# A change to a kernel

A Trainium2 kernel in raw Bass. Each change is traced through the code before it is run; then its result is given, and at the end why.

## The inputs

From the reference program:

~~~python
kernel_name = 'mk_gnn_resnorm_d2_gnn_r8_7d9b43'
_drawn_inputs = setup_inputs
def setup_inputs(seed: int=0):
    np.random.seed(seed)
    _w = jnp.asarray
    def _rec_inputs():
        import jax
        import jax.numpy as jnp
        _gk = jax.random.key(seed)
        x = 0.0001712 + 1 * jax.random.normal(jax.random.fold_in(_gk, 1), (12500, 16), jnp.float32)
        src = jax.random.randint(jax.random.fold_in(_gk, 2), (400000,), 0, 12500, jnp.int32)
        dst = jax.random.randint(jax.random.fold_in(_gk, 3), (400000,), 0, 12500, jnp.int32)
        _o = jnp.argsort(dst, stable=True)
        src = src[_o]
        dst = dst[_o]
        return (x, src, dst)
    x, src, dst = _rec_inputs()
    def _L0_gnn_setup():
        import jax, jax.numpy as jnp
        import numpy as np
        STALK_DIM = 16
        N_NODES = 6250
        N_EDGES = 50000
        HIDDEN = 64
        key = jax.random.key(seed)
        k1, k2, k3, k4 = jax.random.split(key, 4)
        d = STALK_DIM
        x = jax.random.normal(k1, (N_NODES, d), dtype=jnp.float32)
        edge_index = jax.random.randint(k2, (2, N_EDGES), 0, N_NODES, dtype=jnp.int64)
        W1 = jax.random.normal(k3, (HIDDEN, 2 * d), dtype=jnp.float32) * (1.0 / np.sqrt(2 * d))
        b1 = jnp.zeros((HIDDEN,), dtype=jnp.float32)
        W2 = jax.random.normal(k4, (d, HIDDEN), dtype=jnp.float32) * (1.0 / np.sqrt(HIDDEN))
        b2 = jnp.zeros((d,), dtype=jnp.float32)
        return {'x': x, 'edge_index': edge_index, 'W1': W1, 'b1': b1, 'W2': W2, 'b2': b2}
    _L0_gnn_all = _L0_gnn_setup()
    _L0_gnn_in = {k: v for k, v in _L0_gnn_all.items() if k in ('W1', 'b1', 'W2', 'b2')}
    del _L0_gnn_all
    def _L1_gnn_setup():
        import jax, jax.numpy as jnp
        import numpy as np
        key = jax.random.key(seed)
        k1, k2, k3, k4 = jax.random.split(key, 4)
        N, E, D = (12500, 400000, 16)
        x = jax.random.normal(k1, (N, D), dtype=jnp.float32)
        edge_index = jax.random.randint(k2, (2, E), 0, N, dtype=jnp.int64)
        s = 1.0 / np.sqrt(D)
        W1 = jax.random.normal(k3, (D, 16), dtype=jnp.float32) * s
        b1 = jnp.zeros((16,), dtype=jnp.float32)
        W2 = jax.random.normal(k4, (16, 16), dtype=jnp.float32) * s
        b2 = jnp.zeros((16,), dtype=jnp.float32)
        return {'x': x, 'edge_index': edge_index, 'W1': W1, 'b1': b1, 'W2': W2, 'b2': b2}
    _L1_gnn_all = _L1_gnn_setup()
    _L1_gnn_in = {k: v for k, v in _L1_gnn_all.items() if k in ('W1', 'b1', 'W2', 'b2')}
    del _L1_gnn_all
    return {'x': x, 'src': src, 'dst': dst, 'L0_gnn_W1': _L0_gnn_in['W1'], 'L0_gnn_b1': _L0_gnn_in['b1'], 'L0_gnn_W2': _L0_gnn_in['W2'], 'L0_gnn_b2': _L0_gnn_in['b2'], 'L1_gnn_W1': _L1_gnn_in['W1'], 'L1_gnn_b1': _L1_gnn_in['b1'], 'L1_gnn_W2': _L1_gnn_in['W2'], 'L1_gnn_b2': _L1_gnn_in['b2']}
def setup_inputs(seed=0):
    import zlib
    import numpy as np
    out = dict(_drawn_inputs(seed))
    spreads = {'L0_gnn_b1': (0.0, 0.8),
     'L0_gnn_b2': (0.0, 0.53),
     'L1_gnn_b1': (0.0, 0.1),
     'L1_gnn_b2': (0.0, 0.1)}
    factors = {}
    for name, (base, spread) in spreads.items():
        noise = np.random.default_rng([zlib.crc32(name.encode()), seed]).standard_normal(out[name].shape)
        drawn = base * np.exp(spread * noise) if base else spread * noise
        out[name] = jnp.asarray(drawn.astype(out[name].dtype))
    for name, factor in factors.items():
        out[name] = (out[name] * factor).astype(out[name].dtype)
    return out
~~~

## The kernel

This version passes the check below. Parts that the changes do not touch are left out, as marked.

~~~python
import math
import numpy as np
import concourse.bass as bass
import concourse.mybir as mybir
from contextlib import ExitStack
def ceil_div(a, b):
    return -(-a // b)
def gnn_kernel(nc, x, src, dst, mlp_w1, mlp_b1, mlp_w2, mlp_b2, gcn_w1, gcn_b1, gcn_w2, gcn_b2, out):
    F32, I32, BF16, U8 = mybir.dt.float32, mybir.dt.int32, mybir.dt.bfloat16, mybir.dt.uint8
    ALU, ACT, AX = mybir.AluOpType, mybir.ActivationFunctionType, mybir.AxisListType
    P = 128
    N, D = x.shape
# ... lines 13 to 16 left out
    NW = NB // 2
# ... lines 18 to 22 left out
    BANK = 512
# ... lines 24 to 26 left out
    CH = 8
    CPR = WID // CH
# ... lines 29 to 31 left out
    NST = 488
    assert NST * P >= (E + (CH - 1) * ROWS) // CH + ROWS * (NW - 1) + (P - 1) * NW
    LW = 512
    NONE = LW * P
    ZERO = NST * P
    FAR = 1 << 20
    BAD = (1 << 22) - 1
    G = NST // 2
# ... lines 40 to 44 left out
    HALF = NB // 2
# ... lines 46 to 53 left out
    XW = 3 * D
    RW = 3 * D + 2
    ctx = ExitStack()
    with ctx:
        ctx.enter_context(nc.allow_non_contiguous_dma(reason="small transposed weights"))
        def sb(name, shape, dt=F32, of=None):
            return (of or ctx).enter_context(nc.sbuf_tensor(name, shape, dt))
        def sem(name):
            return ctx.enter_context(nc.semaphore(name))
        def dram(name, shape, dt=F32):
            return nc.dram_tensor(name, shape, dt, kind="Internal").ap()
        dst_samples = dram("dst_samples", [P, BLOCKS])
        dst_blocks = dram("dst_blocks", [P * BLOCKS, BLOCK])
        key_rows = dram("key_rows", [EP, P])
        chunk_keys = dram("chunk_keys", [P * CPR, CH])
        dst_wide = dram("dst_wide", [P, WID], BF16)
        xd_rows = dram("xd_rows", [P * CPR, CH * XW])
        src_list = dram("src_list", [NONE, 1])
        dst_list = dram("dst_list", [NONE, 1])
# ... lines 73 to 79 stand in the diff
        before = sb("before", [P, P])
        first = sb("first", [P, P])
# ... lines 82 to 86 left out
        b1c = sb("b1c", [P, 1])
# ... lines 88 to 98 left out
        src_idx = sb("src_idx", [P, LW], I32)
        dst_idx = sb("dst_idx", [P, LW], I32)
# ... lines 101 to 141 left out
        pb = ExitStack()
# ... lines 143 to 170 left out
        tots = sb("tots", [P, 2, NW], of=pb)
        sts_i = sb("sts_i", [P, 2, NW], I32, of=pb)
        sts = sb("sts", [P, 2, NW + 1], of=pb)
        sts_end = sb("sts_end", [P, 2, NW + 1], of=pb)
        lead = sb("lead", [P, 2, NW + 1], of=pb)
        cums = sb("cums", [P, NW], of=pb)
        shift = sb("shift", [P, 1], of=pb)
        at_src = sb("at_src", [P, NW], of=pb)
# ... lines 179 to 185 stand in the diff
        pad_c = sb("pad_c", [P, 1], of=pb)
        put_pad = sb("put_pad", [P, 1], I32, of=pb)
        val_pad = sb("val_pad", [P, 1], of=pb)
        lists = sb("lists", [P, 2, LW], of=pb)
        list_keep = sb("list_keep", [P, 2, LW], of=pb)
# ... lines 191 to 222 left out
        xs_buf = [sb(f"xs_buf{k}", [P, 2, CH, XW], of=pe_) for k in range(4)]
# ... lines 224 to 229 left out
        hid = sb("hid", [P, 4, BANK], of=pe_)
        refl = [sb(f"refl{k}", [P, 2 * CH, 2, D], of=pe_) for k in range(4)]
# ... lines 232 to 234 left out
        whole = [sb(f"whole{k}", [P, 2 * CH, 2, D], of=pe_) for k in range(2)]
# ... lines 236 to 240 left out
        msg_out = [sb(f"msg_out{k}", [P, 2, 2 * CH, RW], BF16, of=pe_) for k in range(2)]
        rel_st = [sb(f"rel_st{k}", [P, 2 * CH, 2], BF16, of=pe_) for k in range(2)]
        pe_.close()
        pf = ExitStack()
        ctx.enter_context(pf)
        got = [sb(f"got{k}", [P, 2, CH * RW], BF16, of=pf) for k in range(4)]
        lane_hot2 = [sb(f"lane_hotb{k}", [P, 2 * CH, 2 * P], BF16, of=pf) for k in range(2)]
        rel_neg2 = sb("rel_negb", [P, FAR_TILES2], of=pf)
        apart2 = sb("apartb", [P, FAR_TILES2, 2 * P], BF16, of=pf)
# ... lines 250 to 256 stand in the diff
        agg = sb("agg", [P, NB, D], of=pf)
        tmp = sb("tmp", [P, NB, D], of=pf)
        node_xt = sb("node_xt", [P, NG * P], of=pf)
        pf.close()
        ps = ctx.enter_context(nc.psum_tensor("ps", [P, 8 * BANK], F32))
# ... lines 262 to 282 left out
        ps_val = [ps[:, k * BANK:k * BANK + CH * 3 * D].rearrange("p (t c) -> p t c", c=3 * D) for k in range(4)]
# ... lines 284 to 301 left out
        list_zeroed, lists_cleared, none_cleared = sem("list_zeroed"), sem("lists_cleared"), sem("none_cleared")
# ... lines 303 to 319 left out
        xd_got = [sem(f"xd_got{k}") for k in range(4)]
# ... lines 321 to 324 left out
        ph_ready, hid_ready = sem("ph_ready"), sem("hid_ready")
        pv_ready, refl_ready = sem("pv_ready"), sem("refl_ready")
        lhot_ready, msgs_ready, group_done = sem("lhot_ready"), sem("msgs_ready"), sem("group_done")
        msgs_cleared, rest_ready, rel_copied, pieces_copied = sem("msgs_cleared"), sem("rest_ready"), sem("rel_copied"), sem("pieces_copied")
        pacc_ready, acc_added = sem("pacc_ready"), sem("acc_added")
        msg_stored = [sem(f"msg_stored{k}") for k in range(2)]
        got_rows = [sem(f"got_rows{k}") for k in range(4)]
        lhot2_ready = [sem(f"lhot2_ready{l}") for l in range(3)]
        pacc2_ready = [sem(f"pacc2_ready{l}") for l in range(3)]
# ... lines 334 to 338 left out
        val_copied = [sem(f"val_copied{l}") for l in range(2)]
        val_stored = [[sem(f"val_stored{l}_{k}") for k in range(2)] for l in range(2)]
        parts_ready = [sem(f"parts_ready{l}") for l in range(3)]
        nt_in, nt_ready, nt_copied, nh_ready = sem("nt_in"), sem("nt_ready"), sem("nt_copied"), sem("nh_ready")
        key_copied = sem("key_copied")
        xs_used = sem("xs_used")
        neg_ready, apart_ready, far_ready = sem("neg_ready"), sem("apart_ready"), sem("far_ready")
# ... lines 346 to 352 left out
        def later(i, q, n):
            return not isinstance(i, int) or i * 4 + q >= n
# ... lines 355 to 357 left out
        flat = "a b -> (a b)"
        key_v = key_rows.rearrange(flat).rearrange("(p t) -> p t", p=P)
        dst_wide_v = dst_wide.rearrange(flat)
# ... lines 361 to 367 stand in the diff
        N_WEIGHTS = 3 * 4 + 2 + 2 + 2 + 2 + 2 * PER
        MARKS = 2 * NW + 1
        LAST = G // 4 - 1
        p3_done = sem("p3_done")
# ... lines 372 to 374 left out
        def _(sp):
# ... lines 376 to 384 left out
            sp.dma_start(key_v, key_f[:, :]).then_inc(keys_stored, 16)
# ... lines 386 to 394 stand in the diff
            sp.dma_start(dst_wide, dst_perm[:, :, :].rearrange("p j e -> p (j e)")).then_inc(sorted_stored, 16)
            sp.wait_ge(marks_put, 16 * MARKS)
            for l, of in enumerate((src_list, dst_list)):
# ... lines 398 to 400 left out
            def load_wide(row, e):
                sp.dma_start(dw_in[e][:, :], dst_wide_v[bass.ds(row * WID, WID)].partition_broadcast(P)).then_inc(dw_got[e], 16)
# ... lines 403 to 418 left out
            sp.dma_start(turn8_v, turned_8[:, :, :]).then_inc(wide_stored, 16)
# ... lines 420 to 459 stand in the diff
            sp.wait_ge(out_stored, 32)
        @block.gpsimd
        def _(pool):
# ... lines 463 to 486 left out
            def gather(into, table, index):
                return pool.indirect_dma_start(out=into, out_offset=None, in_=table,
                                               in_offset=bass.IndirectOffsetOnAxis(index, 0))
            pool.wait_ge(blocks_stored, 32)
            for s in range(PROBES):
                pool.wait_ge(probe_ready, s + 1)
                for h in range(HALF):
                    at = s % 2 * HALF + h
                    gather(found[:, h, :], dst_samples if s < 2 else dst_blocks, probe_i[:, at:at + 1]).then_inc(found_got, 16)
# ... lines 496 to 499 left out
            for c in range(COLS):
                gather(keys[0][:, c * P:(c + 1) * P], key_rows, seg_idx[:, c:c + 1]).then_inc(seg_got, 16)
            def mark(into, at, value):
                pool.indirect_dma_start(out=into, out_offset=bass.IndirectOffsetOnAxis(at, 0), in_=value, in_offset=None,
                                        bounds_check=NONE - 1, oob_is_err=False).then_inc(marks_put, 16)
            pool.wait_ge(lists_cleared, 32)
# ... lines 506 to 512 stand in the diff
            for s in range(NST):
                if s % 4 == 0:
                    pool.wait_ge(rowx_copied, 2 + s // 4)
                gather(src_key[:, s * CH:(s + 1) * CH], chunk_keys, src_idx[:, s:s + 1]).then_inc(keys_got, 16)
# ... lines 517 to 546 stand in the diff
            w1_t = mlp_w1.rearrange("o f -> f o")
# ... lines 548 to 574 left out
            def root(n):
                act.wait_ge(sqrt_in, n)
# ... lines 577 to 582 stand in the diff
                at = act.value_load(row_at[0:1, bass.ds(row, 1)], min_val=0, max_val=NW * 12 * D)
                act.activation(row_tab[e][:, :], parts[:, bass.ds(at, 12 * D)], ACT.Copy).then_inc(rtab_ready, 1)
            def copy_row(i, e, more=True, warm=True):
# ... lines 586 to 613 left out
            def tables(i, q):
                for h in range(2):
                    at = act.value_load(wide_at[0:1, 0, bass.ds(i * 8 + (2 * q + h), 1)], min_val=0, max_val=NW * 12 * D)
                    last = act.activation(wide_tab[q % 2][:, h, :], parts[:, bass.ds(at, 12 * D)], ACT.Copy)
                last.then_inc(wtab_ready, 1)
            def put_x(i, q):
                s = q % 4
                act.wait_ge(px_ready, i * 4 + (q + 1))
                act.wait_ge(xd_got[s], i * 32 + (32 * (q // 4) + 32))
                pair = pair_x[q % 2][:, :, :].rearrange("p h (t c) -> p h t c", c=2 * D)
                act.activation(pair[:, :, :, 0:D], ps_x[:, :, :, 0:D], ACT.Copy)
                act.activation(xs_buf[s][:, :, :, 2 * D:3 * D], ps_x[:, :, :, D:2 * D], ACT.Copy)
                act.activation(pair[:, :, :, D:2 * D], xs_buf[s][:, :, :, 0:D], ACT.Copy).then_inc(x_ready, 1)
            def copy_rel(i, q):
                if later(i, q, 2):
# ... lines 629 to 637 stand in the diff
                for t in range(FAR_TILES):
                    last = act.activation(apart[:, t, :], iota_b[:, :], ACT.Abs, bias=rel_neg[:, t:t + 1])
                last.then_inc(apart_ready, 1)
                act.wait_ge(apart_ready, i * 4 + (q + 1))
                if later(i, q, 2):
                    act.wait_ge(pacc_ready, i * 4 + (q - 1))
                act.activation(lane_hot[q % 2][:, NEAR:, :], apart[:, :, :], ACT.Relu, scale=-1.0,
                               bias=ones[:, 0:1]).then_inc(far_ready, 1)
            def copy_pieces(i, q):
                s = q % 2
# ... lines 648 to 693 stand in the diff
                for q in range(4):
# ... lines 695 to 702 stand in the diff
            def far_hots2(l, i, q):
                act.activation(rel_neg2[:, :], dst_key[:, bass.ds(i * (8 * CH) + (2 * CH * q + NEAR2), FAR_TILES2), 0], ACT.Copy,
                               scale=-1.0).then_inc(neg2_ready, 1)
                act.wait_ge(neg2_ready, i * 4 + (l * G + q + 1))
                if l > 0 or later(i, q, 1):
                    act.wait_ge(far2_ready, i * 4 + (l * G + q))
                for t in range(FAR_TILES2):
                    last = act.activation(apart2[:, t, :], iota_b[:, :], ACT.Abs, bias=rel_neg2[:, t:t + 1])
                last.then_inc(apart2_ready, 1)
                act.wait_ge(apart2_ready, i * 4 + (l * G + q + 1))
                if later(i, q, 2):
                    act.wait_ge(pacc2_ready[l], i * 8 + (2 * q - 2))
# ... lines 715 to 721 stand in the diff
                               ACT.Copy).then_inc(key_copied, 1)
            act.wait_ge(pacc_ready, G)
            for q in range(4):
                copy_keys(0, q)
                act.wait_ge(key_copied, q + 1)
                far_hots2(0, 0, q)
            with act.Fori(1, G // 4) as i:
                for q in range(4):
                    copy_keys(i, q)
                    act.wait_ge(key_copied, i * 4 + (q + 1))
                    far_hots2(0, i, q)
            root(3)
            for l in range(2):
# ... lines 735 to 740 left out
                def tables2(i, q):
                    for h in range(2):
                        at = act.value_load(wide_at[0:1, 1, bass.ds(i * 8 + (2 * q + h), 1)], min_val=0, max_val=NW * 6 * D)
                        last = act.activation(wide_tab2[q % 2][:, h, :], parts[:, bass.ds(at, 6 * D)], ACT.Copy)
                    last.then_inc(wtab2_ready[l], 1)
                def copy_vals(i, q, ahead=True, warm=True):
                    for h in range(2):
                        act.wait_ge(pval_ready[l], i * 8 + (2 * q + h + 1))
# ... lines 749 to 756 stand in the diff
                    copy_vals(0, q, warm=q >= 2)
                with act.Fori(1, LAST) as i:
# ... lines 759 to 771 left out
        def _(pe):
# ... lines 773 to 848 left out
            def expand(i, q):
                s = q % 2
                pe.wait_ge(whot_ready, i * 4 + (q + 1))
                pe.wait_ge(wtab_ready, i * 4 + (q + 1))
                for h in range(2):
                    for t in range(CH):
                        for half in range(2):
                            for part in range(3):
                                at = (half * 3 + part) * 2 * D
                                e = (h * CH + t) * P
                                last = mm(ps_x[:, h, t, :], wide_hot[s][:, half, e:e + P], wide_tab[s][:, h, at:at + 2 * D],
                                          start=half == part == 0, stop=half == 1 and part == 2)
                last.then_inc(px_ready, 1)
            def collect(i, q):
                s = q % 2
                pe.wait_ge(msgs_ready, i * 4 + (q + 1))
                pe.wait_ge(pieces_copied, i * 4 + (q + 1))
# ... lines 866 to 869 left out
                for h in range(2):
                    for t in range(CH):
                        for half in range(2):
                            last = mm(ps_acc[h][:, half * 3 * D:(half + 1) * 3 * D],
# ... lines 874 to 886 stand in the diff
                for c in range(4):
# ... lines 888 to 897 stand in the diff
                for h in range(2):
                    pe.wait_ge(hid_ready, i * 8 + (2 * q + h + 1))
                    for t in range(CH):
                        at = (2 * h + t // 4) * P
# ... lines 902 to 907 stand in the diff
                for q in range(4):
                    turn(i, q)
            for q in range(4):
                turn(LAST, q, ahead=q < 3)
            for q in range(1, 4):
                collect(LAST, q)
# ... lines 914 to 920 stand in the diff
                        if warm:
# ... lines 922 to 928 stand in the diff
                        last.then_inc(pacc2_ready[l], 1)
                for q in range(4):
                    add_group(0, q, warm=q >= 2)
                with pe.Fori(1, G // 4) as i:
# ... lines 933 to 935 left out
            for l in (1, 2):
# ... lines 937 to 946 left out
                def expand_vals(i, q, warm=True):
# ... lines 948 to 950 left out
                    for h in range(2):
                        if warm:
                            pe.wait_ge(val_copied[l - 1], i * 8 + (2 * q + h - 3))
# ... lines 954 to 966 left out
        def _(dve):
# ... lines 968 to 970 left out
            def step(ins):
                done[0] += 1
                ins.then_inc(dve_done, 1)
                dve.wait_ge(dve_done, base[0] + done[0])
# ... lines 975 to 1002 left out
            def one_hots(e, col):
# ... lines 1004 to 1008 left out
                v.tensor_tensor(hot_hi[e][:, :, :], hi.to_broadcast([P, NB, T]), iota_lo[:, 0:NB, :], ALU.is_equal).then_inc(hot_ready, 1)
# ... lines 1010 to 1130 left out
            v.memset(list_keep[:, :, :], 0.0).then_inc(list_zeroed, 1)
# ... lines 1132 to 1236 left out
            step(v.tensor_tensor(small[0][:, 0:NW], small[0][:, 0:NW], tots[:, 1, :], ALU.subtract))
            step(v.tensor_tensor(small[0][:, 0:NW], lead[:, 1, 0:NW], small[0][:, 0:NW], ALU.subtract))
            step(v.tensor_tensor(small[0][:, 0:NW], small[0][:, 0:NW], row_hot[:, :], ALU.mult))
            step(v.tensor_reduce(shift[:, :], small[0][:, 0:NW], AX.X, ALU.add))
# ... lines 1241 to 1256 stand in the diff
            v.tensor_tensor(put_pad[:, :], pad_c[:, :], small[2][:, 0:1], ALU.add)
            v.memset(val_pad[:, :], float(ZERO + 1)).then_inc(marks_ready, 1)
# ... lines 1259 to 1261 left out
            for c in range(LW // P):
                last = v.tensor_scalar(iota_w[:, c * P:(c + 1) * P], iota_f[:, :], float(c * P), None, ALU.add)
            step(last)
            for l in range(2):
# ... lines 1266 to 1271 stand in the diff
            for l in range(2):
                last = v.tensor_tensor_scan(list_val[:, l, :], list_keep[:, l, :], lists[:, l, :], 0.0, ALU.mult, ALU.add)
# ... lines 1274 to 1293 left out
            for l, (to, top) in enumerate(((src_idx, P * CPR - 1), (dst_idx, ZERO + P - 1))):
                last = v.tensor_scalar(to[:, :].rearrange("p (r c) -> p c r", c=LW // P),
                                       ps_list[l].rearrange("p (c r) -> p c r", r=P), -1.0, float(top), ALU.add, ALU.min)
# ... lines 1297 to 1303 stand in the diff
            v.memset(xd_out[1][:, :, :], 0.0).then_inc(xd_cleared, 1)
            def row_hots(i, e, warm=True):
                dve.wait_ge(dw_got[e], i * 16 + 16)
                if warm:
# ... lines 1308 to 1320 left out
            dve.wait_ge(keys_got, 16 * NST)
# ... lines 1322 to 1329 left out
            v.tensor_tensor(src_rel[:, 0:n].rearrange("p (s c) -> p s c", c=CH), half_i[:, :].rearrange("p (s c) -> p s c", c=CH),
                            wide_base[:, 0:NST].unsqueeze(2).to_broadcast([P, NST, CH]), ALU.subtract).then_inc(rel_ready, 1)
# ... lines 1332 to 1352 left out
            def acc_at(i, q, h, kind):
                return dve.value_load(wide_at[0:1, kind, bass.ds(i * 8 + (2 * q + h), 1)], min_val=0, max_val=NW * 6 * D)
# ... lines 1355 to 1360 left out
            def lane_hots(i, q, piece):
                s, at = q % 2, slice(piece * 4, min(piece * 4 + 4, NEAR))
# ... lines 1363 to 1373 left out
            def turn(i, q, ahead=True, begins=True):
                s, p = q % 2, (q - 1) % 2
                ends, sums = later(i, q, 1), later(i, q, 3)
# ... lines 1377 to 1382 left out
                def put(ins):
                    done[0] += 1
                    ins.then_inc(dve_done, 1)
                    return done[0]
                def need(n):
                    dve.wait_ge(dve_done, base[0] + n)
                if sums:
                    at = [acc_at(i, q - 3, h, 1) for h in range(2)]
                if ahead:
                    wide_hot_half(i, q + 2, 0)
                if sums:
                    sums_of(i, q - 3, 0, at)
                if ahead:
                    wide_hot_half(i, q + 2, 1)
                if sums:
                    sums_of(i, q - 3, 1, at)
                if ends:
                    dve.wait_ge(xs_used, i * 4 + q)
# ... lines 1401 to 1430 left out
                if ends:
                    need(b4)
                    if later(i, q, 3):
                        dve.wait_ge(pieces_copied, i * 4 + (q - 2))
                    v.tensor_tensor(whole[p][:, :, :, :], mb, pb_, ALU.subtract).then_inc(group_done, 1)
                    lane_hots(i, q - 1, 1)
                if begins:
                    need(a7)
                    v.tensor_tensor(mirr[s][:, :, ::-1, :], xw, pa_, ALU.subtract).then_inc(xs_used, 1)
                if ends:
                    dve.wait_ge(group_done, i * 4 + q)
                    v.tensor_tensor(low[p][:, :, :, :], whole[p][:, :, :, :], top_half(whole[p]), ALU.subtract).then_inc(rest_ready, 1)
# ... lines 1443 to 1449 stand in the diff
                last = v.memset(msg_out[k][:, :, :, :], 0.0)
# ... lines 1451 to 1467 left out
            turn(LAST, 4, ahead=False, begins=False)
            for q in range(2, 4):
                dve.wait_ge(pacc_ready, LAST * 4 + (q + 1))
                for h in range(2):
# ... lines 1472 to 1481 stand in the diff
                    if l == 0:
                        dve.wait_ge(key_copied, i * 4 + (q + 1))
                    if warm > 1:
                        dve.wait_ge(pacc2_ready[l], i * 8 + (2 * q - 2))
                    cuts = [0, 5, 9, NEAR2]
                    if warm > 0:
                        at = [acc_at(i, q - 1, h, 2) for h in range(2)]
                    for k in range(3):
                        t = slice(cuts[k], cuts[k + 1])
                        last = lanes(lane_hot2[s][:, t, :], rel[:, t, :], t.stop - t.start)
                        if k < 2 and warm > 0:
                            dve.wait_ge(pacc2_ready[l], i * 8 + (2 * q + k - 1))
                            add_at(i, q - 1, k, at[k], ps_sum[(q - 1) % 2 * 2 + k], acc2_added[l])
                    last.then_inc(lhot2_ready[l], 1)
                for q in range(4):
                    turn(0, q, warm=q)
                with dve.Fori(1, G // 4) as i:
                    for q in range(4):
                        turn(i, q)
                for h in range(2):
                    dve.wait_ge(pacc2_ready[l], LAST * 8 + (7 + h))
                    add_sums(LAST, 3, h, ps_sum[2 + h], acc2_added[l], 2)
                dve.wait_ge(acc2_added[l], 2 * G)
# ... lines 1505 to 1519 left out
            step(v.tensor_tensor(agg[:, :, :], agg[:, :, :], per_node(dis), ALU.mult))
# ... lines 1521 to 1526 stand in the diff
            for l in (1, 2):
# ... lines 1528 to 1544 left out
                dve.wait_ge(pval_ready[l - 1], 2 * G)
                dve.wait_ge(val_copied[l - 1], 2 * G)
# ... lines 1547 to 1574 left out
~~~

## The check

Each version is built for the chip and then run in the instruction-level simulator with its race detector on. The run must end, and the outputs must be finite and agree with the reference within bounds. A version can fail by a data race, a semaphore race, a deadlock, NaN or inf, wrong values, a read of memory that it has not written, or a refusal by the build. The simulator fills memory that was never written with NaN and refuses most reads of bytes that still belong to an earlier tile.

## Change 1, to the kernel above

~~~diff
--- before.py
+++ after.py
@@ -73,7 +73,6 @@
         src_wide = dram("src_wide", [LW, CH * P], BF16)
         src_byte = dram("src_byte", [LW, CH * P], U8)
         msg_rows = dram("msg_rows", [ZERO + P, CH * RW], BF16)
-        val_rows = dram("val_rows", [ZERO + P, CH * 3 * D], BF16)
         ident = sb("ident", [P, P])
         ident_b = sb("ident_b", [P, P], BF16)
         ones = sb("ones", [P, P])
@@ -179,7 +178,6 @@
         at_dst = sb("at_dst", [P, NW], of=pb)
         none_at = sb("none_at", [P, NW], of=pb)
         put_src = sb("put_src", [P, NW], I32, of=pb)
-        put_dst = sb("put_dst", [P, NW], I32, of=pb)
         val_src = sb("val_src", [P, NW], of=pb)
         val_dst = sb("val_dst", [P, NW], of=pb)
         pad_f = sb("pad_f", [P, NW + 1], of=pb)
@@ -250,7 +248,7 @@
         sw_in2 = [sb(f"sw_inb{k}", [P, 2 * CH * P], U8, of=pf) for k in range(4)]
         wide_hot2 = [sb(f"wide_hotb{k}", [P, 2, 2 * CH * P], BF16, of=pf) for k in range(2)]
         wide_tab2 = [sb(f"wide_tabb{k}", [P, 2, 6 * D], BF16, of=pf) for k in range(2)]
-        val_out = [sb(f"val_out{k}", [P, 2, CH, 3 * D], BF16, of=pf) for k in range(2)]
+        val_out = [sb(f"val_out{k}", [P, 2, CH, RW], BF16, of=pf) for k in range(2)]
         node_h = sb("node_h", [P, NBP, D], of=pf)
         node_t = sb("node_t", [P, NB, D], of=pf)
         rest_t = sb("rest_t", [P, NB, D], of=pf)
@@ -361,7 +359,6 @@
         src_wide_v = src_wide.rearrange(flat)
         xd_v = xd_rows.rearrange(flat).rearrange("(s e c) -> e s c", e=P, c=COLS * XW)
         msg_v = msg_rows[0:ZERO, :].rearrange("(s p) c -> p s c", p=P)
-        val_v = val_rows[0:ZERO, :].rearrange("(s p) c -> p s c", p=P)
         turn_v = src_wide_v.rearrange("(t k p) -> k t p", k=P, p=P)
         src_byte_v = src_byte.rearrange(flat)
         turn8_v = src_byte_v.rearrange("(t k p) -> k t p", k=P, p=P)
@@ -386,9 +383,6 @@
             sp.wait_ge(list_zeroed, 1)
             for to in (src_list, dst_list):
                 sp.dma_start(to.rearrange("(p c) o -> p (c o)", p=P), list_keep[:, 0, :]).then_inc(lists_cleared, 16)
-            zero_b = list_keep[:, :, :].rearrange("p l c -> p (l c)").bitcast(BF16)
-            sp.dma_start(msg_rows[ZERO:ZERO + P, :], zero_b[:, 0:CH * RW]).then_inc(none_cleared, 16)
-            sp.dma_start(val_rows[ZERO:ZERO + P, :], zero_b[:, 0:CH * 3 * D]).then_inc(none_cleared, 16)
             sp.wait_ge(sorted_ready, 1)
             sp.dma_start(chunk_keys.rearrange("(p c) k -> p (c k)", p=P), sorted_keys[:, :]).then_inc(sorted_stored, 16)
             sp.wait_ge(sorted_ready, 2)
@@ -420,40 +414,41 @@
             sp.wait_ge(wide_stored, 32)
             def load_src(to, got_it, g, of=src_wide_v):
                 sp.dma_start(to[:, :], of[bass.ds(g * (2 * CH * P), 2 * CH * P)].partition_broadcast(P)).then_inc(got_it, 16)
-            def store_msgs(i, q):
-                sp.wait_ge(msgs_ready, i * 4 + (q + 1))
-                sp.wait_ge(pieces_copied, i * 4 + (q + 1))
-                sp.dma_start(msg_v[:, bass.ds(i * 8 + 2 * q, 2), :],
-                             msg_out[q % 2][:, 0, :, :].rearrange("p (s t) c -> p s (t c)", s=2)).then_inc(msg_stored[q % 2], 16)
             for q in range(4):
                 load_src(sw_in[q], sw_got[q], q)
             for q in range(4):
                 sp.wait_ge(whot_ready, q + 1)
                 load_src(sw_in[q], sw_got[q], q + 4)
-            store_msgs(0, 0)
             with sp.Fori(1, LAST) as i:
                 for q in range(4):
                     sp.wait_ge(whot_ready, i * 4 + (q + 1))
                     load_src(sw_in[q], sw_got[q], i * 4 + (q + 4))
-                    store_msgs(i, q - 3)
-            for q in range(-3, 4):
-                store_msgs(LAST, q)
+            def load_rows(l, i, q, warm=True):
+                if warm:
+                    sp.wait_ge(pacc2_ready[l], i * 8 + (2 * q - 6))
+                    if l == 0:
+                        sp.wait_ge(key_copied, i * 4 + (q - 3))
+                sp.dma_start(got[q][:, :, :], msg_v[:, bass.ds(i * 8 + 2 * q, 2), :]).then_inc(got_rows[q], 16)
+            def load_all(l):
+                for q in range(4):
+                    load_rows(l, 0, q, warm=False)
+                with sp.Fori(1, G // 4) as i:
+                    for q in range(4):
+                        load_rows(l, i, q)
+            sp.wait_ge(p3_done, 1)
+            for k in range(2):
+                sp.wait_ge(msg_stored[k], 32 * (G // 2))
+            load_all(0)
             for l in range(2):
-                def store_vals(i, q):
-                    sp.wait_ge(val_copied[l], i * 8 + (2 * q + 2))
-                    sp.dma_start(val_v[:, bass.ds(i * 8 + 2 * q, 2), :],
-                                 val_out[q % 2][:, :, :, :].rearrange("p s t c -> p s (t c)")).then_inc(val_stored[l][q % 2], 16)
-                if l == 0:
-                    sp.wait_ge(p3_done, 1)
                 for q in range(4):
                     load_src(sw_in2[q], sw2_got[l][q], q, src_byte_v)
                 with sp.Fori(0, LAST) as i:
                     for q in range(4):
                         sp.wait_ge(whot2_ready[l], i * 4 + (q + 1))
                         load_src(sw_in2[q], sw2_got[l][q], i * 4 + (q + 4), src_byte_v)
-                        store_vals(i, q)
-                for q in range(4):
-                    store_vals(LAST, q)
+                for k in range(2):
+                    sp.wait_ge(val_stored[l][k], 32 * (G // 2))
+                load_all(l + 1)
             sp.wait_ge(out_ready, 1)
             sp.dma_start(out[0:(NB - 1) * P, :].rearrange(by_lo, l=P), agg[:, 0:NB - 1, :]).then_inc(out_stored, 16)
             sp.dma_start(out[(NB - 1) * P:N, :], agg[0:TAIL, NB - 1, :]).then_inc(out_stored, 16)
@@ -506,7 +501,7 @@
             pool.wait_ge(marks_ready, 1)
             for b in range(NW):
                 mark(src_list, put_src[:, b:b + 1], val_src[:, b:b + 1])
-                mark(dst_list, put_dst[:, b:b + 1], val_dst[:, b:b + 1])
+                mark(dst_list, put_src[:, b:b + 1], val_dst[:, b:b + 1])
             mark(dst_list, put_pad[:, :], val_pad[:, :])
             pool.wait_ge(sorted_stored, 32)
             pool.wait_ge(idx_ready, 1)
@@ -517,30 +512,32 @@
             for e in range(2):
                 pool.wait_ge(xd_stored[e], 16 * (P // 2))
             pool.wait_ge(wide_stored, 32)
-            for g in range(G):
-                if g >= 4:
-                    pool.wait_ge(xs_used, g - 3)
-                for h in range(2):
-                    gather(xs_buf[g % 4][:, h, :, :].rearrange("p t c -> p (t c)"), xd_rows,
-                           src_idx[:, 2 * g + h:2 * g + h + 1]).then_inc(xd_got[g % 4], 16)
-            def gather_rows(l, table, width):
+            def scatter(index, rows):
+                return pool.indirect_dma_start(out=msg_rows, out_offset=bass.IndirectOffsetOnAxis(index, 0), in_=rows, in_offset=None)
+            LAG = 7
+            pool.wait_ge(none_cleared, 16 * (NST // 4))
+            for g in range(G + LAG):
+                if g < G:
+                    if g >= 4:
+                        pool.wait_ge(xs_used, g - 3)
+                    for h in range(2):
+                        gather(xs_buf[g % 4][:, h, :, :].rearrange("p t c -> p (t c)"), xd_rows,
+                               src_idx[:, 2 * g + h:2 * g + h + 1]).then_inc(xd_got[g % 4], 16)
+                if g >= LAG:
+                    j = g - LAG
+                    pool.wait_ge(msgs_ready, j + 1)
+                    pool.wait_ge(pieces_copied, j + 1)
+                    for h in range(2):
+                        scatter(dst_idx[:, 2 * j + h:2 * j + h + 1],
+                                msg_out[j % 2][:, 0, h * CH:(h + 1) * CH, :].rearrange("p t c -> p (t c)")).then_inc(msg_stored[j % 2], 16)
+            for l in range(2):
+                for k in range(4):
+                    pool.wait_ge(got_rows[k], 16 * (G // 4) * (l + 1))
                 for g in range(G):
-                    if g >= 4:
-                        pool.wait_ge(pacc2_ready[l], 2 * (g - 4) + 2)
-                        if l == 0:
-                            pool.wait_ge(key_copied, g - 3)
                     for h in range(2):
-                        gather(got[g % 4][:, h, 0:CH * width], table,
-                               dst_idx[:, 2 * g + h:2 * g + h + 1]).then_inc(got_rows[g % 4], 16)
-            pool.wait_ge(p3_done, 1)
-            pool.wait_ge(none_cleared, 32)
-            for k in range(2):
-                pool.wait_ge(msg_stored[k], 16 * (G // 2))
-            gather_rows(0, msg_rows, RW)
-            for l in (1, 2):
-                for k in range(2):
-                    pool.wait_ge(val_stored[l - 1][k], 16 * (G // 2))
-                gather_rows(l, val_rows, 3 * D)
+                        pool.wait_ge(val_copied[l], 2 * g + h + 1)
+                        scatter(dst_idx[:, 2 * g + h:2 * g + h + 1],
+                                val_out[g % 2][:, h, :, :].rearrange("p t c -> p (t c)")).then_inc(val_stored[l][g % 2], 16)
         @block.scalar
         def _(act):
             act.wait_ge(weights_cleared, 1)
@@ -577,6 +574,12 @@
                 act.activation(st[1][:, :], st[0][:, :], ACT.Sqrt).then_inc(sqrt_out, 1)
             root(1)
             root(2)
+            act.wait_ge(list_zeroed, 1)
+            rows_flat = msg_rows[0:ZERO, :].rearrange("(p n) c -> p (n c)", p=P)
+            zero_b = list_keep[:, :, :].rearrange("p l c -> p (l c)").bitcast(BF16)
+            span = 4 * CH * RW
+            for c in range(0, NST * CH * RW, span):
+                act.dma_start(rows_flat[:, c:c + span], zero_b[:, 0:span]).then_inc(none_cleared, 16)
             act.wait_ge(at_ready, 1)
             act.wait_ge(xd_cleared, 1)
             def row_table(row, e):
@@ -629,9 +632,12 @@
                     act.wait_ge(lhot_ready, i * 4 + (q - 1))
                 rel = src_rel[:, bass.ds(i * (8 * CH) + 2 * CH * q, 2 * CH)]
                 act.activation(rel_st[q % 2][:, :, :], rel.unsqueeze(2).to_broadcast([P, 2 * CH, 2]), ACT.Copy).then_inc(rel_copied, 1)
-            def far_hots(i, q):
+            def lane_ends(i, q):
+                if later(i, q, 1):
+                    act.wait_ge(apart_ready, i * 4 + q)
                 act.activation(rel_neg[:, :], src_rel[:, bass.ds(i * (8 * CH) + (2 * CH * q + NEAR), FAR_TILES)], ACT.Copy,
                                scale=-1.0).then_inc(neg_ready, 1)
+            def far_hots(i, q):
                 act.wait_ge(neg_ready, i * 4 + (q + 1))
                 if later(i, q, 1):
                     act.wait_ge(far_ready, i * 4 + q)
@@ -648,46 +654,52 @@
                 act.wait_ge(rest_ready, i * 4 + (q + 1))
                 if later(i, q, 2):
                     act.wait_ge(pacc_ready, i * 4 + (q - 1))
-                    act.wait_ge(msg_stored[s], i * 32 + 16 * (q // 2))
+                    act.wait_ge(msg_stored[s], i * 64 + 32 * (q // 2))
                 else:
                     act.wait_ge(msgs_cleared, 1)
                 act.activation(msg_out[s][:, 0, :, 3 * D], dst_rel[:, bass.ds(i * (8 * CH) + 2 * CH * q, 2 * CH)], ACT.Copy)
                 for c, of in enumerate((whole[s], low[s])):
                     last = act.activation(msg_out[s][:, :, :, c * D:(c + 1) * D].rearrange("p s t c -> p t s c"), top_half(of), ACT.Copy)
                 last.then_inc(pieces_copied, 1)
-            def turn(i, q, ahead=2):
+            def turned_pairs(i, q):
                 act.wait_ge(pt_ready, i * 4 + (q + 1))
                 if later(i, q, 1):
                     act.wait_ge(ph_ready, i * 4 + q)
                 act.activation(xt[:, :], ps_t, ACT.Copy).then_inc(xt_copied, 1)
-                if later(i, q, 3):
-                    copy_pieces(i, q - 3)
-                if ahead > 1:
-                    tables(i, q + 2)
-                if later(i, q, 1):
-                    copy_rel(i, q - 1)
-                act.wait_ge(ph_ready, i * 4 + (q + 1))
-                if later(i, q, 1):
-                    act.wait_ge(pv_ready, i * 4 + q)
-                for h in range(2):
-                    at = slice(h * 2 * P, (h + 1) * 2 * P)
-                    act.activation(hid[:, :, at], ps[:, 0:4 * BANK].rearrange("p (b c) -> p b c", b=4)[:, :, at],
-                                   ACT.Relu, bias=b1c[:, :]).then_inc(hid_ready, 1)
-                if ahead > 0:
-                    put_x(i, q + 1)
-                if later(i, q, 1):
-                    far_hots(i, q - 1)
+            def reflected(i, q):
                 act.wait_ge(pv_ready, i * 4 + (q + 1))
                 if later(i, q, 2):
                     act.wait_ge(xs_used, i * 4 + (q - 1))
                 if later(i, q, 4):
                     act.wait_ge(group_done, i * 4 + (q - 3))
                 of = ps_v.rearrange("p t (s c) -> p t s c", s=2)
-                act.activation(refl[q][:, :, :, :], of, ACT.Copy)
+                act.activation(refl[q % 4][:, :, :, :], of, ACT.Copy)
                 act.activation(sqr[q % 2][:, :, :, :], of, ACT.Square).then_inc(refl_ready, 1)
+            def turn(i, q, ahead=2):
+                if later(i, q, 1):
+                    reflected(i, q - 1)
+                if later(i, q, 3):
+                    copy_pieces(i, q - 3)
+                act.wait_ge(ph_ready, i * 4 + (q + 1))
+                for h in range(2):
+                    at = slice(h * 2 * P, (h + 1) * 2 * P)
+                    act.activation(hid[:, :, at], ps[:, 0:4 * BANK].rearrange("p (b c) -> p b c", b=4)[:, :, at],
+                                   ACT.Relu, bias=b1c[:, :]).then_inc(hid_ready, 1)
+                if ahead > 1:
+                    tables(i, q + 2)
+                if ahead > 0:
+                    put_x(i, q + 1)
+                if later(i, q, 1):
+                    copy_rel(i, q - 1)
+                    lane_ends(i, q - 1)
+                if ahead > 0:
+                    turned_pairs(i, q + 1)
+                if later(i, q, 1):
+                    far_hots(i, q - 1)
             for q in range(2):
                 tables(0, q)
             put_x(0, 0)
+            turned_pairs(0, 0)
             for q in range(4):
                 turn(0, q)
             with act.Fori(1, LAST) as i:
@@ -695,8 +707,10 @@
                     turn(i, q)
             for q in range(4):
                 turn(LAST, q, ahead=3 - q)
+            reflected(LAST, 3)
             copy_pieces(LAST, 1)
             copy_rel(LAST, 3)
+            lane_ends(LAST, 3)
             far_hots(LAST, 3)
             for q in (2, 3):
                 copy_pieces(LAST, q)
@@ -715,7 +729,7 @@
                 act.activation(lane_hot2[q % 2][:, NEAR2:, :], apart2[:, :, :], ACT.Relu, scale=-1.0,
                                bias=ones[:, 0:1]).then_inc(far2_ready, 1)
             def copy_keys(i, q):
-                act.wait_ge(got_rows[q], i * 32 + 32)
+                act.wait_ge(got_rows[q], i * 16 + 16)
                 rel = got[q][:, :, :].rearrange("p h (t c) -> p h t c", c=RW)[:, :, :, 3 * D]
                 to = dst_key[:, bass.ds(i * (8 * CH) + 2 * CH * q, 2 * CH), :]
                 act.activation(to.rearrange("p (h t) k -> p h t k", h=2), rel.unsqueeze(3).to_broadcast([P, 2, CH, 2]),
@@ -749,8 +763,8 @@
                         if h == 1 and ahead:
                             tables2(i, q + 2)
                         if h == 0 and warm:
-                            act.wait_ge(val_stored[l][q % 2], i * 32 + 16 * (q // 2))
-                        act.activation(val_out[q % 2][:, h, :, :], ps_val[q % 2 * 2 + h], ACT.Copy).then_inc(val_copied[l], 1)
+                            act.wait_ge(val_stored[l][q % 2], i * 64 + 32 * (q // 2))
+                        act.activation(val_out[q % 2][:, h, :, 0:3 * D], ps_val[q % 2 * 2 + h], ACT.Copy).then_inc(val_copied[l], 1)
                 for q in range(2):
                     tables2(0, q)
                 for q in range(4):
@@ -874,13 +888,14 @@
                                       lane_hot[s][:, h * CH + t, half * P:(half + 1) * P], msg_out[s][:, 1, h * CH + t, 0:3 * D],
                                       start=t == half == 0, stop=t == CH - 1 and half == 1)
                 last.then_inc(pacc_ready, 1)
-            def turn(i, q, ahead=True):
+            def pairs_turned(i, q):
                 pe.wait_ge(x_ready, i * 4 + (q + 1))
                 if later(i, q, 1):
                     pe.wait_ge(xt_copied, i * 4 + q)
                 for c in range(4):
                     last = nc.tensor.transpose(ps_t[:, c * P:(c + 1) * P], pair_x[q % 2][:, c // 2, c % 2 * P:(c % 2 + 1) * P], ident[:, :])
                 last.then_inc(pt_ready, 1)
+            def turn(i, q, ahead=True):
                 pe.wait_ge(xt_copied, i * 4 + (q + 1))
                 if later(i, q, 1):
                     pe.wait_ge(hid_ready, i * 8 + 2 * q)
@@ -888,10 +903,12 @@
                     rows = slice(c * 2 * D, (c + 1) * 2 * D)
                     last = mm(ps_h[c], w1r[rows, :], xt[rows, :], start=True, stop=True)
                 last.then_inc(ph_ready, 1)
+                if ahead:
+                    expand(i, q + 1)
                 if later(i, q, 3):
                     collect(i, q - 3)
                 if ahead:
-                    expand(i, q + 1)
+                    pairs_turned(i, q + 1)
                 if later(i, q, 1):
                     pe.wait_ge(refl_ready, i * 4 + q)
                 mm(ps_v, top3[:, :], b2p[:, :, :], start=True, stop=False)
@@ -902,6 +919,7 @@
                         last = mm(ps_v[:, h * CH + t, :], hid[:, t % 4, at:at + P], w2c[:, :], start=False, stop=h == 1 and t == CH - 1)
                 last.then_inc(pv_ready, 1)
             expand(0, 0)
+            pairs_turned(0, 0)
             for q in range(4):
                 turn(0, q)
             with pe.Fori(1, LAST) as i:
@@ -914,7 +932,7 @@
             def sums(l):
                 def add_group(i, q, warm=True):
                     s = q % 2
-                    pe.wait_ge(got_rows[q], i * 32 + (l * G * 8 + 32))
+                    pe.wait_ge(got_rows[q], i * 16 + (l * G * 4 + 16))
                     pe.wait_ge(lhot2_ready[l], i * 4 + (q + 1))
                     pe.wait_ge(far2_ready, i * 4 + (l * G + q + 1))
                     for h in range(2):
@@ -922,7 +940,7 @@
                             pe.wait_ge(acc2_added[l], i * 8 + (2 * q + h - 3))
                         for t in range(CH):
                             for half in range(2):
-                                at = t * (RW if l == 0 else 3 * D)
+                                at = t * RW
                                 last = mm(ps_sum[q % 2 * 2 + h][:, half * 3 * D:(half + 1) * 3 * D],
                                           lane_hot2[s][:, h * CH + t, half * P:(half + 1) * P], got[q % 4][:, h, at:at + 3 * D],
                                           start=t == half == 0, stop=t == CH - 1 and half == 1)
@@ -1241,16 +1259,15 @@
             step(v.tensor_tensor(shift[:, :], shift[:, :], ps_fore[:, NW:NW + 1], ALU.add))
             step(v.tensor_scalar(at_dst[:, :], cums[:, :], shift[:, :], None, ALU.add))
             v.tensor_tensor(put_src[:, :], at_src[:, :], none_at[:, :], ALU.add)
-            v.tensor_tensor(put_dst[:, :], at_dst[:, :], none_at[:, :], ALU.add)
             step(v.tensor_scalar(small[1][:, 0:1], lane[:, :], float(CPR), 1.0, ALU.mult, ALU.add))
             v.tensor_scalar(val_src[:, :], rear[:, 0:NW], small[1][:, 0:1], None, ALU.add)
-            v.tensor_scalar(val_dst[:, :], at_src[:, :], 1.0, None, ALU.add)
-            step(v.tensor_scalar(pad_f[:, 0:NW], sts[:, 1, 0:NW], float(P), None, ALU.mult))
-            step(v.tensor_tensor(pad_f[:, 0:NW], pad_f[:, 0:NW], tots[:, 1, :], ALU.is_equal))
+            v.tensor_scalar(val_dst[:, :], at_dst[:, :], 1.0, None, ALU.add)
+            step(v.tensor_scalar(pad_f[:, 0:NW], sts[:, 0, 0:NW], float(P), None, ALU.mult))
+            step(v.tensor_tensor(pad_f[:, 0:NW], pad_f[:, 0:NW], tots[:, 0, :], ALU.is_equal))
             step(v.tensor_scalar(pad_f[:, 0:NW], pad_f[:, 0:NW], float(FAR), None, ALU.mult))
-            step(v.tensor_tensor(pad_f[:, 0:NW], pad_f[:, 0:NW], tots[:, 1, :], ALU.add))
-            v.tensor_copy(pad_f[:, NW:NW + 1], lead[:, 1, NW:NW + 1])
-            step(v.tensor_tensor(pad_f[:, 0:NW], pad_f[:, 0:NW], lead[:, 1, 0:NW], ALU.add))
+            step(v.tensor_tensor(pad_f[:, 0:NW], pad_f[:, 0:NW], tots[:, 0, :], ALU.add))
+            v.tensor_copy(pad_f[:, NW:NW + 1], lead[:, 0, NW:NW + 1])
+            step(v.tensor_tensor(pad_f[:, 0:NW], pad_f[:, 0:NW], lead[:, 0, 0:NW], ALU.add))
             step(v.tensor_tensor(pad_f[:, :], pad_f[:, :], ident[:, 0:NW + 1], ALU.mult))
             step(v.tensor_reduce(pad_c[:, :], pad_f[:, :], AX.X, ALU.add))
             step(v.tensor_scalar(small[2][:, 0:1], lane[:, :], float(NW), float(FAR), ALU.is_gt, ALU.mult))
@@ -1266,6 +1283,7 @@
                 last = v.tensor_scalar(ended[:, l, :], iota_w[:, :], end_c[:, l:l + 1], None, ALU.is_ge)
             last.then_inc(ended_ready, 1)
             dve.wait_ge(lists_loaded, 32)
+            dve.wait_ge(none_cleared, 16 * (NST // 4))
             v.tensor_scalar(list_keep[:, :, :], lists[:, :, :], 0.0, None, ALU.is_equal)
             step(v.tensor_scalar(lists[:, :, :], lists[:, :, :], 1.0, None, ALU.max))
             v.tensor_reduce(list_end[:, 2:4], list_keep[:, :, :], AX.X, ALU.min)
@@ -1297,7 +1315,6 @@
             last.then_inc(idx_ready, 1)
             dve.wait_ge(idx_ready, 1)
             dve.wait_ge(sorted_stored, 32)
-            dve.wait_ge(none_cleared, 32)
             dve.sem_inc(at_ready, 1)
             v.memset(xd_out[0][:, :, :], 0.0)
             v.memset(src_key[:, NST * CH:], 0.0)
@@ -1443,7 +1460,7 @@
                     lane_hots(i, q - 1, 2)
                     dve.wait_ge(rest_ready, i * 4 + q)
                     if later(i, q, 3):
-                        dve.wait_ge(msg_stored[p], i * 32 + 16 * ((q - 1) // 2))
+                        dve.wait_ge(msg_stored[p], i * 64 + 32 * ((q - 1) // 2))
                     v.tensor_tensor(msg_out[p][:, :, :, 2 * D:3 * D].rearrange("p s t c -> p t s c"), low[p][:, :, :, :],
                                     top_half(low[p]), ALU.subtract).then_inc(msgs_ready, 1)
             for k in range(2):
@@ -1472,10 +1489,9 @@
                     add_sums(LAST, q, h, ps_acc[h], acc_added, 1)
             dve.wait_ge(acc_added, 2 * G)
             for k in range(2):
-                dve.wait_ge(msg_stored[k], 16 * (G // 2))
+                dve.wait_ge(msg_stored[k], 32 * (G // 2))
             dve.sem_inc(p3_done, 2)
             def collect(l):
-                width = RW if l == 0 else 3 * D
                 def turn(i, q, warm=2):
                     s = q % 2
                     rel = dst_key[:, bass.ds(i * (8 * CH) + 2 * CH * q, 2 * CH), :]
@@ -1521,6 +1537,8 @@
             step(v.tensor_tensor(agg[:, :, :], agg[:, :, :], node_x[:, 0:NB, :], ALU.add))
             step(v.tensor_scalar(agg[:, :, :], agg[:, :, :], 0.0, None, ALU.max))
             step(v.tensor_tensor(agg[:, :, :], agg[:, :, :], node_x[:, 0:NB, :], ALU.add))
+            for k in range(2):
+                step(v.memset(val_out[k][:, :, :, :], 0.0))
             step(v.memset(node_h[:, :, :], 0.0))
             step(layernorm(3, node_h[:, 0:NB, :], agg[:, :, :]))
             v.tensor_copy(node_x[:, 0:NB, :], node_h[:, 0:NB, :]).then_inc(nt_in, 1)
~~~

### Trace

1. Hunks in order.
- `val_rows`, `val_v` and `put_dst` go. `val_out` widens from 3*D=48 to RW=50 columns.
- SP loses the zeroing of `msg_rows[ZERO:]` and both store helpers, and gains `load_rows`/`load_all` into `got`.
- Marks for `dst_list` use `put_src`, with `val_dst = at_dst + 1`. `pad_f` reads index 0 of `sts`, `tots` and `lead`.
- Pool scatters `msg_out` and `val_out` through `dst_idx` into `msg_rows`, with LAG=7.
- ACT zeroes `msg_rows[0:ZERO]` by DMA. Its turn is re-cut into `turned_pairs`, `reflected` and `lane_ends`.
- PE splits off `pairs_turned` and reorders expand and collect.
- Counts on `msg_stored`, `val_stored`, `got_rows` and `none_cleared` change. DVE memsets `val_out`.

2. Zeroing. `rows_flat` has NST*CH*RW = 488*400 = 195200 columns per partition. `span` = 1600, so there are 122 DMAs, and `16 * (NST // 4)` = 1952 is exact. `zero_b` has 2*512*2 = 2048 bf16 columns, so 1600 fit. ACT waits `list_zeroed`. DVE overwrites `list_keep` only after `dve.wait_ge(none_cleared, 16 * (NST // 4))`. Pool waits for the same total before any scatter.

3. Could that DVE wait deadlock? ACT issues these DMAs after `root(1)` and `root(2)`, which wait on `sqrt_in`. The DVE lines that feed the two roots are left out. The printed part between the list loads and `at_ready` holds no root, so no cycle is shown. This is an open dependency, not a fault.

4. Permutation. Formerly position at_dst held at_src; now position at_src holds at_dst. The scan adds one per slot, so each run is still consecutive. Pads must follow the list's own windows, which are now the source ones; `lead[:, 0, ...]`, `tots[:, 0, :]` and `sts[:, 0, ...]` agree. A full or empty window gets FAR and is dropped by `bounds_check=NONE - 1`. Real slots therefore reach distinct rows below ZERO, and pad slots reach ZERO and up, clipped at ZERO+P-1, inside the tensor's ZERO+P rows. Unscattered destination rows stay zero, key column included, which replaces the old zero row.

5. Do pad scatters collide? Beyond the last window the index saturates at ZERO+127, so one scatter can name that row repeatedly, and neighbouring scatters can write it too. The Trainium skill's DMA page says two DMAs on one engine are not ordered, and that a repeated index in one scatter keeps one writer's data. Those rows are never read: `msg_v` covers only `msg_rows[0:ZERO, :]`. No value depends on the winner. Still, `scatter` for h=0 and h=1 has no wait between, so a detector that follows indirect addresses exactly could object. This stays a risk, though `mark` likewise issues unwaited scatters into one tensor.

6. Pool order against DVE. In turn n DVE waits `msg_stored` for group n-3. That scatter is issued in pool iteration n+4, behind gather n+4, which waits `xs_used` at n+1. DVE raises `xs_used` to n+1 in turn n at `mirr`, ahead of the `msg_stored` wait. The scatter also needs `pieces_copied` for n-3, from the start of ACT turn n, after `reflected(n-1)`. For n=10: iteration 14 waits `xs_used` 11, given by DVE turn 10, so the ring is open. ACT `copy_pieces(n-3)` needs scatter n-5, in iteration n+2, which waits `xs_used` n-1 from DVE turn n-2. At the end, iterations 244 to 250 only scatter groups 237 to 243.

7. Counts. Group g has two scatters, 32 per group per parity. `i * 64 + 32 * (q // 2)` at i=1, q=-3 gives 0, meaning group 1 has no predecessor of its parity. At i=1, q=2 it gives 96 = groups 0, 2 and 4. The group's own scatters wait for its messages, so no later increments can fill that total. The final value is 32*122 in SP and in DVE.

8. ACT and PE reorder.
- `hid` is rewritten after `reflected(i, q - 1)` has waited for `pv_ready` of the former group, which replaces the removed wait.
- `xt` is rewritten by `turned_pairs(i, q + 1)` after `ph_ready` q+1.
- `ps_t` is rewritten after `xt_copied` q. `ps_x` is rewritten by expand(n+1) in turn n, after `pairs_turned(n)` in turn n-1 waited for `x_ready` n+1.
- `wide_tab[(n+2)%2]` is rewritten after `ph_ready` n+1, which follows expand(n) on PE.
- `rel_neg` is rewritten after `apart_ready` of the group before.
- `refl[q % 4]` with q=-1 gives slot 3, as needed.

9. Cycle in the new order? In turn n PE does ph(n), expand(n+1), collect(n-3), pairs_turned(n+1). expand(n+1) needs `tables(n+1)` and `whot`, both from turn n-1. collect(n-3) needs `copy_pieces(n-3)`, early in ACT turn n. `put_x(n+1)` precedes `turned_pairs(n+1)` on ACT. The PE value product then needs `refl_ready` n, from the opening of ACT turn n. The chain advances. The tail calls `reflected(LAST, 3)` before the final copies, giving 244 `refl_ready`.

10. Loads. `got_rows[q]` rises by 16 per load, 61*16 = 976 per layer, and PE's `l * G * 4` = 976. A warm load waits `pacc2_ready` 2g-6 = 2(g-4)+2, and for l=0 also `key_copied` g-3, so `got[q]` is free. Unwarmed loads of the next layer follow full `val_stored`, hence the earlier sums. `got` overlays phase memory but `p3_done` precedes it.

11. Values. Pool waits for all 976*(l+1) before overwriting `msg_rows`, and SP waits 32*122 on each `val_stored[l][k]` before reading back. Both scatters of a reused `val_out` slot are awaited at h=0 by `i * 64 + 32 * (q // 2)`. Columns 48 and 49 come from the DVE memset, stepped before the node values that ACT later copies, so no unwritten bytes reach the scatter. `at = t * RW` matches the new stride. SP's `sw_in2` loads now follow `load_all(0)`; PE's sums of layer 0 do not use them, so they cannot block those loads.

12. Weighing. No certain fault was met. The riskiest access is the scatter into shared pad rows above ZERO; `msg_v = msg_rows[0:ZERO, :]` makes its contents irrelevant, though not its overlap. Next comes the unseen feed of the roots before the new DVE wait. The forecast is a pass, with a DRAM write race as the likeliest alternative.

Verdict before the run: it passes the check (chance of passing: 66 in 100).

### Result

The version failed with a data race.

~~~text
RaceCondition: Single-core race (core 0)
WRITE(msg_rows) without proper synchronization with prior op WRITE(msg_rows) that updates msg_stored0 to 3536, but this WRITE only waited on msg_stored0 >= 3520. Both are SDMA packets (numbered per (queue, engine) ring, over the whole run, in the order their producers registered them): prior is packet #1720 on SWDGE queue 0 (qPoolDynamic) engine 15; current is packets on SWDGE queue 0 (qPoolDynamic) engines 0,1,2,3,4,5,6,7,8,9,10,11,12,13,14,15 (#1721 on engine 0): one is a single packet on engine 15 and the other is sprayed over several engines, of which that one is not known to move, alone,  [cut]
Prior Instruction I-6466 :  PL DMACopy out=[dt.bfloat16@msg_rows_set:[[400, 62592], [1, 400]]] in=[dt.bfloat16@msg_out0_set:[[1600, 128], [1, 400]], dt.int32@dst_idx_set+440:[[512, 128], [1, 1]], R[Pool_last_index_6464]] queue=qPoolDynamic mode=Copy oob_is_err=True cce_op=AluOpType.bypass single_packet=False ant_dge_precooked=False  update:S[msg_stored0]+=16
Current Instruction I-6469 :  PL DMACopy out=[dt.bfloat16@msg_rows_set:[[400, 62592], [1, 400]]] in=[dt.bfloat16@msg_out0_set+400:[[1600, 128], [1, 400]], dt.int32@dst_idx_set+441:[[512, 128], [1, 1]], R[Pool_last_index_6467]] queue=qPoolDynamic mode=Copy oob_is_err=True cce_op=AluOpType.bypass single_packet=False ant_dge_precooked=False  update:S[msg_stored0]+=16
~~~

## Trying a fix

Step 5 found it: I-6466 and I-6469 are the h=0 and h=1 scatters of group 220 (`dst_idx` columns 440, 441; `msg_stored0` 3520 to 3536), likely meeting in pad rows. A repair must drop indices from `ZERO` up, for both message and value scatters. The message is cut.

~~~diff
--- before.py
+++ after.py
@@ -514,5 +514,6 @@
             pool.wait_ge(wide_stored, 32)
             def scatter(index, rows):
-                return pool.indirect_dma_start(out=msg_rows, out_offset=bass.IndirectOffsetOnAxis(index, 0), in_=rows, in_offset=None)
+                return pool.indirect_dma_start(out=msg_rows, out_offset=bass.IndirectOffsetOnAxis(index, 0), in_=rows, in_offset=None,
+                                               bounds_check=ZERO - 1, oob_is_err=False)
             LAG = 7
             pool.wait_ge(none_cleared, 16 * (NST // 4))
~~~

Real slots name distinct rows below `ZERO`, so with pads dropped no two scatters of a layer share bytes, and nothing reads the dropped rows. `mark` already relies on such drops keeping the full 16 per DMA. The risk is the unit of the bound, since `mark` has one-element rows; `Pool_last_index` points to row indices. A later race in the new scatter or load order could still show. A pass is likelier than not. Chance of passing: 80 in 100.

The patched version passed the check.

The run confirms that dropping indices from `ZERO` up clears the race, and that the bound does not lose needed rows; it was not run on a chip. The pad-row reading leaned on left-out lines; the pass bears it out. The patch cures the fault, repeated rows within one scatter included, adds no wait and gives up no overlap. Dropping these indices is not the only possible repair, as "must" suggests: waits between the scatters would order them too, but would leave the repeated rows within one scatter. `msg_rows` still has `ZERO + P` rows, of which the last 128 are now unused and could go.

## Why change 1 failed

The rule that decides is the check's: two writes that overlap need an order between them, whether or not the bytes are read later. The Trainium skill's DMA page adds that nothing orders DMAs across the 16 engines; only a completion semaphore does. Before the change these lines were gathers: many reads may share a pad row, and `msg_rows` and `val_rows` were written by plain stores to distinct rows.

On a chip the unrepaired version (not run) would likely give the same output: `msg_v` reads only `msg_rows[0:ZERO, :]`.

The trace in hindsight. Step 5 found the place and let it go: "No value depends on the winner." The check fails on an unordered overlapping write, read later or not, so that argument answers only the question of wrong values. By its own account the index saturates beyond the last window, so the overlap is structural: two neighbouring columns that both hold the clipped row `ZERO + P - 1` meet there on every schedule. Step 12 carried this over as "the likeliest alternative".

The comparison with `mark` was false comfort. Marks carry `bounds_check=NONE - 1, oob_is_err=False`, which drops their `FAR` entries, and their remaining targets are meant to be distinct. The clip in `(dst_idx, ZERO + P - 1)`, the pad start in `val_pad` and the wait-free `for h in range(2)` were all printed and pointed to the fault beforehand, though some lines between the scan and the clip are left out.

Step 3's open dependency did not hang: the failing run got past the zeroing to the scatters, and the patched version ran to its end. The counts in steps 2, 7 and 10 hold.

To carry over. When a gather through padded indices becomes a scatter, check whether the pad slots of scatters that no wait orders name the same row, and whether one scatter names a row twice. Shared dummy rows were harmless to read, but two unordered scatters that write one are a reported race even if nothing reads it back.
